# Rescheduling of per-tile work on the GpSimd, Vector and Tensor queues in the hand-synchronised graph-attention kernel

A Trainium2 kernel in raw Bass, reviewed for correctness before it was run.

## The reference

~~~python
import numpy as np
import jax
import jax.numpy as jnp
def _softmax(x, axis=-1):
    return jax.nn.softmax(x, axis=axis)
def _gelu(x):
    return jax.nn.gelu(x, approximate=True)
def _silu(x):
    return jax.nn.silu(x)
def _sigmoid(x):
    return jax.nn.sigmoid(x)
def _layernorm(x, axis=-1, eps=1e-05):
    m = jnp.mean(x, axis=axis, keepdims=True)
    v = jnp.var(x, axis=axis, keepdims=True)
    return (x - m) / jnp.sqrt(v + eps)
def _scatter_add(tgt, idx, src, axis=0):
    return tgt.at[idx].add(src)
def _segment_sum(src, seg, n):
    return jax.ops.segment_sum(src, seg, n)
kernel_name = 'mk_gnn_preln_d1_gnn_r64_18f078'
def setup_inputs(seed: int=0):
    np.random.seed(seed)
    _w = jnp.asarray
    def _rec_inputs():
        import jax
        import jax.numpy as jnp
        _gk = jax.random.key(seed)
        x = -0.0003713 + 1 * jax.random.normal(jax.random.fold_in(_gk, 1), (50000, 256), jnp.float32)
        src = jax.random.randint(jax.random.fold_in(_gk, 2), (12500,), 0, 50000, jnp.int32)
        dst = jnp.minimum((50000 * jax.random.uniform(jax.random.fold_in(_gk, 3), (12500,)) ** 2.0).astype(jnp.int32), 49999)
        _o = jnp.argsort(dst, stable=True)
        src = src[_o]
        dst = dst[_o]
        edge_attr_256 = 9.41057e-06 + 1 * jax.random.normal(jax.random.fold_in(_gk, 11), (12500, 256), jnp.float32)
        return (x, src, dst, edge_attr_256)
    x, src, dst, edge_attr_256 = _rec_inputs()
    def _L0_gnn_setup():
        import jax, jax.numpy as jnp
        import numpy as np
        N, E, NIN, H, C = (50000, 12500, 256, 8, 32)
        HC = H * C
        key = jax.random.key(seed)
        ks = jax.random.split(key, 12)
        s = 0.05
        x = jax.random.normal(ks[0], (N, NIN), dtype=jnp.float32)
        edge_index = jax.random.randint(ks[1], (2, E), 0, N, dtype=jnp.int64)
        edge_attr = jax.random.normal(ks[2], (E, NIN), dtype=jnp.float32)
        Wq = jax.random.normal(ks[3], (NIN, HC), dtype=jnp.float32) * s
        bq = jax.random.normal(ks[4], (HC,), dtype=jnp.float32) * s
        Wk = jax.random.normal(ks[5], (NIN, HC), dtype=jnp.float32) * s
        bk = jax.random.normal(ks[6], (HC,), dtype=jnp.float32) * s
        Wv = jax.random.normal(ks[7], (NIN, HC), dtype=jnp.float32) * s
        bv = jax.random.normal(ks[8], (HC,), dtype=jnp.float32) * s
        We = jax.random.normal(ks[9], (NIN, HC), dtype=jnp.float32) * s
        Ws = jax.random.normal(ks[10], (NIN, HC), dtype=jnp.float32) * s
        bs = jax.random.normal(ks[11], (HC,), dtype=jnp.float32) * s
        return {'x': x, 'edge_index': edge_index, 'edge_attr': edge_attr, 'Wq': Wq, 'bq': bq, 'Wk': Wk, 'bk': bk, 'Wv': Wv, 'bv': bv, 'We': We, 'Ws': Ws, 'bs': bs}
    _L0_gnn_all = _L0_gnn_setup()
    _L0_gnn_in = {k: v for k, v in _L0_gnn_all.items() if k in ('Wq', 'bq', 'Wk', 'bk', 'Wv', 'bv', 'We', 'Ws', 'bs')}
    del _L0_gnn_all
    return {'x': x, 'src': src, 'dst': dst, 'edge_attr_256': edge_attr_256, 'L0_gnn_Wq': _L0_gnn_in['Wq'], 'L0_gnn_bq': _L0_gnn_in['bq'], 'L0_gnn_Wk': _L0_gnn_in['Wk'], 'L0_gnn_bk': _L0_gnn_in['bk'], 'L0_gnn_Wv': _L0_gnn_in['Wv'], 'L0_gnn_bv': _L0_gnn_in['bv'], 'L0_gnn_We': _L0_gnn_in['We'], 'L0_gnn_Ws': _L0_gnn_in['Ws'], 'L0_gnn_bs': _L0_gnn_in['bs']}
def reference(x, src, dst, edge_attr_256, L0_gnn_Wq, L0_gnn_bq, L0_gnn_Wk, L0_gnn_bk, L0_gnn_Wv, L0_gnn_bv, L0_gnn_We, L0_gnn_Ws, L0_gnn_bs):
    import jax
    import jax.numpy as jnp
    def _L0_gnn_ref(x, edge_index, edge_attr, Wq, bq, Wk, bk, Wv, bv, We, Ws, bs):
        import jax, jax.numpy as jnp
        import numpy as np
        N, E, NIN, H, C = (50000, 12500, 256, 8, 32)
        HC = H * C
        src, dst = (edge_index[0], edge_index[1])
        n = x.shape[0]
        q = (x @ Wq + bq).reshape(n, H, C)
        k = (x @ Wk + bk).reshape(n, H, C)
        v = (x @ Wv + bv).reshape(n, H, C)
        e = (edge_attr @ We).reshape(-1, H, C)
        k_j = k[src] + e
        v_j = v[src] + e
        q_i = q[dst]
        alpha = jnp.sum(q_i * k_j, axis=-1) / jnp.sqrt(jnp.float32(C))
        amax = jax.ops.segment_max(alpha, dst, num_segments=n)
        ex = jnp.exp(alpha - amax[dst])
        denom = jax.ops.segment_sum(ex, dst, num_segments=n)
        alpha = ex / denom[dst]
        out = jax.ops.segment_sum(v_j * alpha[:, :, None], dst, num_segments=n)
        out = out.reshape(n, HC)
        out = out + x @ Ws + bs
        return out
    edge_index = jnp.stack([src, dst])
    h = jnp.maximum(_layernorm(x, axis=-1), 0.0)
    x = x + _L0_gnn_ref(h, edge_index, edge_attr_256, L0_gnn_Wq, L0_gnn_bq, L0_gnn_Wk, L0_gnn_bk, L0_gnn_Wv, L0_gnn_bv, L0_gnn_We, L0_gnn_Ws, L0_gnn_bs)
    return x
_drawn_inputs = setup_inputs
def setup_inputs(seed=0):
    import zlib
    import numpy as np
    out = dict(_drawn_inputs(seed))
    spreads = {}
    factors = {'L0_gnn_bq': 8.0, 'L0_gnn_Wk': 3.501, 'L0_gnn_bk': 8.0, 'L0_gnn_bv': 3.217}
    for name, (base, spread) in spreads.items():
        noise = np.random.default_rng([zlib.crc32(name.encode()), seed]).standard_normal(out[name].shape)
        drawn = base * np.exp(spread * noise) if base else spread * noise
        out[name] = jnp.asarray(drawn.astype(out[name].dtype))
    for name, factor in factors.items():
        out[name] = (out[name] * factor).astype(out[name].dtype)
    return out
~~~

## The kernel before

This version passed the check below.

~~~python
from contextlib import ExitStack
import concourse.bass as bass
from concourse import mybir
F32 = mybir.dt.float32
I32 = mybir.dt.int32
BF16 = mybir.dt.bfloat16
ALU = mybir.AluOpType
ACT = mybir.ActivationFunctionType
AX = mybir.AxisListType
P = 128
def build(nc, x, src, dst, edge_attr, Wq, bq, Wk, bk, Wv, bv, We, Ws, bs, out):
    N, D = x.shape
    E = src.shape[0]
    C = 32
    H = D // C
    KC = D // P
    HD = C + 1
    SCALE = float(C) ** -0.5
    EPS = 1e-5
    JT = 4
    GROUP = JT * P
    TILES = -(-E // P)
    FULL = N // GROUP
    REST = N - FULL * GROUP
    RJ = 3
    RP = REST // RJ
    assert FULL == TILES - 1 and RP * RJ == REST and RP <= P and TILES % 2 == 0
    LAST_EDGES = E - (TILES - 1) * P
    PADDED = TILES * P
    PAD_DST = 1 << 16
    SKIP = 1 << 17
    NEG = -3.0e38
    APART = 2.0 ** 110
    assert N < PAD_DST
    dst_table = nc.dram_tensor("dst_table", (PADDED + 2,), F32, kind="Internal").ap()
    src_table = nc.dram_tensor("src_table", (PADDED,), I32, kind="Internal").ap()
    edge_table = nc.dram_tensor("edge_table", (PADDED,), I32, kind="Internal").ap()
    ctx = ExitStack()
    with ctx:
        def sb(name, shape, dt=F32):
            return ctx.enter_context(nc.sbuf_tensor(name, shape, dt))
        def sem(name):
            return ctx.enter_context(nc.semaphore(name))
        def sem2(name):
            return [sem(f"{name}{u}") for u in range(2)]
        w_qs = sb("w_qs", [P, KC, 2 * D])
        w_kv = sb("w_kv", [P, KC, 2 * D])
        w_e = sb("w_e", [P, KC, D])
        ones3 = sb("ones3", [3, P], BF16)
        bias_row = sb("bias_row", [1, 2 * D])
        bias_part = [sb(f"bias_part{k}", [1, 2 * D], BF16) for k in range(3)]
        bias3 = sb("bias3", [3, 2 * D], BF16)
        bs_all = sb("bs_all", [P, D])
        bvs_all = sb("bvs_all", [P, D])
        ident = sb("ident", [P, P])
        minus_half = sb("minus_half", [P, JT + 2])
        last_row = sb("last_row", [P, 1])
        raw_dst = sb("raw_dst", [TILES, P], I32)
        raw_src = sb("raw_src", [TILES, P], I32)
        raw_edge = sb("raw_edge", [TILES, P], I32)
        ends = sb("ends", [1, 2])
        scaled_dst = sb("scaled_dst", [TILES, P])
        table_i = sb("table_i", [TILES, 2, P], I32)
        table_f = sb("table_f", [TILES, 4, P])
        dst_col = sb("dst_col", [P, TILES + 1])
        same_next = sb("same_next", [P, TILES])
        dst_next = sb("dst_next", [P, TILES])
        gather_rows = sb("gather_rows", [P, TILES, 3], I32)
        scatter_rows = sb("scatter_rows", [P, TILES], I32)
        x_in = [sb(f"x_in{u}", [P, JT, D]) for u in range(2)]
        x_bs = [sb(f"x_bs{u}", [P, JT, D]) for u in range(2)]
        y_out = [sb(f"y_out{u}", [P, JT, D]) for u in range(2)]
        normed = [sb(f"normed{u}", [P, JT, D]) for u in range(2)]
        hT = [sb(f"hT{j}", [P, 2, KC, P]) for j in range(2)]
        rows_now = [sb(f"rows_now{u}", [P, 3], I32) for u in range(2)]
        x_src = [sb(f"x_src{u}", [P, D]) for u in range(2)]
        x_dst = [sb(f"x_dst{u}", [P, D]) for u in range(2)]
        e_in = [sb(f"e_in{u}", [P, D]) for u in range(2)]
        dst_row = [sb(f"dst_row{u}", [P, P + 2]) for u in range(2)]
        edge_normed = [sb(f"edge_normed{u}", [P, 2, D]) for u in range(2)]
        bn = sb("bn", [P, JT + 2, 6])
        stats = [sb(f"stats{u}", [P, JT + 2, 2]) for u in range(2)]
        var_eps = sb("var_eps", [P, JT + 2])
        shift = [sb(f"shift{u}", [P, JT + 2]) for u in range(2)]
        rstd = [sb(f"rstd{u}", [P, JT + 2]) for u in range(2)]
        hT_edge = sb("hT_edge", [P, 2, KC, P])
        eT = sb("eT", [P, KC, P])
        e_sb = sb("e_sb", [P, D])
        q_sb = sb("q_sb", [P, D])
        k_sb = sb("k_sb", [P, D])
        qk = sb("qk", [P, D])
        v_sb = sb("v_sb", [P, D])
        alpha = sb("alpha", [P, H])
        breaks = sb("breaks", [H, P + 1])
        run_max = [sb(f"run_max{u}", [H, P]) for u in range(2)]
        seg_max = sb("seg_max", [H, P])
        rise = sb("rise", [H, 1])
        below = sb("below", [P, H])
        weighted = sb("weighted", [P, H, HD])
        same = [sb(f"same{u}", [P, P]) for u in range(2)]
        carry_to = [sb(f"carry_to{u}", [P, P]) for u in range(2)]
        fade = sb("fade", [P, H])
        sums_sb = sb("sums_sb", [P, H, HD])
        carried = sb("carried", [P, H, HD])
        recip = sb("recip", [P, H])
        attn = sb("attn", [P, D])
        final = sb("final", [P, TILES, D])
        SLOTS = 7
        scatter_now = sb("scatter_now", [P, SLOTS], I32)
        assert TILES % SLOTS == 0 and SLOTS <= 2 * JT
        def staged(slot):
            return x_bs[slot // JT][:, slot % JT, :]
        def bank(name):
            return ctx.enter_context(nc.psum_tensor(name, [P, 512], F32))
        ps_hT_edge = bank("ps_hT_edge")
        ps_hT = bank("ps_hT")
        ps_y = [bank(f"ps_y{j}") for j in range(2)]
        ps_sums_bank = bank("ps_sums")
        ps_qs = bank("ps_qs")
        ps_kv = bank("ps_kv")
        ps_e = bank("ps_e")
        ps_sums = ps_sums_bank[:, 0:H * HD]
        ps_alphaT = ps_e[0:H, 0:P]
        ps_seg_max = ps_e[:, P:P + H]
        ps_rise = ps_e[:, P + H:P + 2 * H]
        ps_eT = ps_e[:, 0:D]
        ps_ev = ps_e[:, D:2 * D]
        ps_tab = ps_qs
        s_weights = sem("weights_loaded")
        s_bias = sem("biases_loaded")
        s_bias_in = sem("bias_row_loaded")
        s_bias_cut = sem("bias_parts_ready")
        s_bias3 = sem("bias3_ready")
        s_bvs = sem("bvs_ready")
        s_const = sem("const_ready")
        s_fill = sem("padding_filled")
        s_raw = sem("raw_indices_loaded")
        s_iota = sem("edge_numbers_ready")
        s_scaled = sem("scaled_dst_ready")
        s_tables = sem("tables_written")
        s_tab_in = sem("tables_loaded")
        s_tab_f = sem("tables_float")
        s_tab_T = sem("tables_transposed")
        s_cols = sem("index_columns_ready")
        s_same_next = sem("same_next_ready")
        s_x = sem2("x_arrived")
        s_row = sem2("dst_row_arrived")
        s_gath = sem2("gathered")
        s_store = sem2("y_stored")
        s_rows_now = sem("rows_now_ready")
        s_bn = sem("bn_ready")
        s_stats = sem("stats_ready")
        s_var = sem("var_eps_ready")
        s_rstd = sem("rstd_ready")
        s_shift = sem("shift_ready")
        s_norm = sem("normed_ready")
        s_edgeT = sem("edge_rows_transposed")
        s_eT = sem("edge_attr_transposed")
        s_nodeT = sem("node_rows_transposed")
        s_hT_edge = sem("hT_edge_ready")
        s_eTs = sem("eT_ready")
        s_hT = sem("hT_ready")
        s_proj = sem("projected")
        s_mm = sem("node_products_done")
        s_xbs = sem("x_bs_ready")
        s_y = sem("y_ready")
        s_e = sem("e_ready")
        s_q = sem("q_ready")
        s_k = sem("k_ready")
        s_qk = sem("qk_ready")
        s_v = sem("v_ready")
        s_part = sem("final_part_ready")
        s_alpha = sem("alpha_ready")
        s_break = sem("breaks_ready")
        s_same = sem("same_ready")
        s_alphaT = sem("alpha_transposed")
        s_run = sem("run_max_ready")
        s_seg = sem("seg_max_ready")
        s_rise = sem("rise_ready")
        s_back = sem("seg_max_back")
        s_below = sem("below_ready")
        s_exp = sem("exp_ready")
        s_fade = sem("fade_ready")
        s_weighted = sem("weighted_ready")
        s_carried = sem("carried_ready")
        s_sums = sem("sums_done")
        s_sums_sb = sem("sums_sb_ready")
        s_recip = sem("recip_ready")
        s_attn = sem("attn_ready")
        s_final = sem("final_ready")
        s_staged = sem("staged_ready")
        s_scat = [sem(f"scattered{k}") for k in range(SLOTS)]
        s_held = sem("waits_held")
        def nodes(n_is_last):
            return (RP, RJ) if n_is_last else (P, JT)
        def wait(eng, s, value):
            if isinstance(value, int) and value <= 0:
                return
            eng.wait_ge(s, value)
        def hold(eng):
            eng.sem_inc(s_held, 1)
        def loop(body, first_peeled=1, last_peeled=1):
            pairs = TILES // 2
            for i in range(first_peeled):
                for u in range(2):
                    body(2 * i + u, i, u)
            yield first_peeled, pairs - last_peeled
            for i in range(pairs - last_peeled, pairs):
                for u in range(2):
                    body(2 * i + u, i, u)
        def run(eng, body, first_peeled=1, last_peeled=1):
            for lo, hi in loop(body, first_peeled, last_peeled):
                with eng.Fori(lo, hi) as i:
                    for u in range(2):
                        body(i * 2 + u, i, u)
        x_groups = x[0:FULL * GROUP, :].rearrange("(g p j) d -> g p j d", p=P, j=JT)
        out_groups = out[0:FULL * GROUP, :].rearrange("(g p j) d -> g p j d", p=P, j=JT)
        x_rest = x[FULL * GROUP:N, :].rearrange("(p j) d -> p j d", j=RJ)
        out_rest = out[FULL * GROUP:N, :].rearrange("(p j) d -> p j d", j=RJ)
        block = ctx.enter_context(nc.Block())
        @block.sync
        def _(sp):
            def load_x(n, u):
                if isinstance(n, int) and n == FULL:
                    sp.dma_start(x_in[u][0:RP, 0:RJ, :], x_rest).then_inc(s_x[u], 16)
                else:
                    sp.dma_start(x_in[u][:, :, :], x_groups[n]).then_inc(s_x[u], 16)
            def load_row(n, u):
                sp.dma_start(dst_row[u][:, :], dst_table[bass.ds(n * P, P + 2)].partition_broadcast(P))\
                    .then_inc(s_row[u], 16)
            def store_y(n, u):
                if isinstance(n, int) and n == FULL:
                    sp.dma_start(out_rest, y_out[u][0:RP, 0:RJ, :]).then_inc(s_store[u], 16)
                else:
                    sp.dma_start(out_groups[n], y_out[u][:, :, :]).then_inc(s_store[u], 16)
            sp.wait_ge(s_fill, 4)
            full = (TILES - 1) * P
            for raw, given in ((raw_dst, dst), (raw_src, src)):
                sp.dma_start(raw[0:TILES - 1, :], given[0:full].rearrange("(t p) -> t p", p=P))\
                    .then_inc(s_raw, 16)
                sp.dma_start(raw[TILES - 1:TILES, 0:LAST_EDGES],
                             given[full:E].rearrange("(t p) -> t p", t=1)).then_inc(s_raw, 16)
            load_x(0, 0)
            load_x(1, 1)
            sp.wait_ge(s_raw, 64)
            sp.wait_ge(s_iota, 1)
            sp.wait_ge(s_scaled, 1)
            for table, raw in ((dst_table[1:PADDED + 1], scaled_dst), (src_table, raw_src),
                               (edge_table, raw_edge)):
                sp.dma_start(table.rearrange("(t p) -> t p", p=P), raw[:, :]).then_inc(s_tables, 16)
            sp.dma_start(dst_table[0:1].rearrange("(t p) -> t p", t=1), ends[:, 0:1]).then_inc(s_tables, 16)
            sp.dma_start(dst_table[PADDED + 1:PADDED + 2].rearrange("(t p) -> t p", t=1), ends[:, 1:2])\
                .then_inc(s_tables, 16)
            sp.wait_ge(s_tables, 80)
            for to, table in ((table_f[:, 0, :], dst_table[1:PADDED + 1]),
                              (table_f[:, 1, :], dst_table[2:PADDED + 2]),
                              (table_i[:, 0, :], src_table), (table_i[:, 1, :], edge_table)):
                sp.dma_start(to, table.rearrange("(t p) -> t p", p=P)).then_inc(s_tab_in, 16)
            load_row(0, 0)
            load_row(1, 1)
            for c in range(KC):
                for w, given in ((w_e[:, c, :], We), (w_qs[:, c, 0:D], Wq), (w_qs[:, c, D:2 * D], Ws),
                                 (w_kv[:, c, 0:D], Wk), (w_kv[:, c, D:2 * D], Wv)):
                    sp.dma_start(w, given[c * P:(c + 1) * P, :]).then_inc(s_weights, 16)
            def step(n, i, u):
                last = isinstance(n, int) and n == FULL
                if not (isinstance(n, int) and n + 2 > FULL):
                    sp.wait_ge(s_norm, n * 3 + 3)
                    hold(sp)
                    sp.wait_ge(s_xbs, n + 1)
                    hold(sp)
                    load_x(n + 2, u)
                    sp.wait_ge(s_same, n + 1)
                    hold(sp)
                    load_row(n + 2, u)
                sp.wait_ge(s_y, n * 2 + 2)
                hold(sp)
                store_y(n, u)
            run(sp, step, first_peeled=0, last_peeled=2)
            for u in range(2):
                sp.wait_ge(s_store[u], 16 * (TILES // 2))
        @block.gpsimd
        def _(pool):
            pool.memset(raw_dst[:, :], PAD_DST).then_inc(s_fill, 1)
            pool.memset(raw_src[:, :], 0).then_inc(s_fill, 1)
            pool.memset(ends[:, 0:1], -APART).then_inc(s_fill, 1)
            pool.memset(ends[:, 1:2], (PAD_DST + 1) * APART).then_inc(s_fill, 1)
            pool.iota(raw_edge[:, :], pattern=[[1, P]], base=0, channel_multiplier=P).then_inc(s_iota, 1)
            pool.memset(ident[:, :], 0.0).then_inc(s_const, 1)
            pool.memset(last_row[:, :], 1.0).then_inc(s_const, 1)
            pool.memset(minus_half[:, :], -0.5).then_inc(s_const, 1)
            pool.memset(sums_sb[:, :, :], 0.0).then_inc(s_const, 1)
            pool.wait_ge(s_const, 4)
            pool.affine_select(out=ident[:, :], in_=ident[:, :], compare_op=ALU.not_equal, fill=1.0,
                               base=0, pattern=[[-1, P]], channel_multiplier=1).then_inc(s_const, 1)
            pool.affine_select(out=last_row[:, :], in_=last_row[:, :], compare_op=ALU.is_ge, fill=0.0,
                               base=-(P - 1), pattern=[[0, 1]], channel_multiplier=1).then_inc(s_const, 1)
            pool.wait_ge(s_bias, 32)
            pool.tensor_tensor(bvs_all[:, :], bvs_all[:, :], bs_all[:, :], ALU.add).then_inc(s_bvs, 1)
            def rstd_of(n, u):
                pool.wait_ge(s_stats, n + 1)
                hold(pool)
                pool.tensor_scalar(var_eps[:, :], stats[u][:, :, 1], EPS, None, ALU.add).then_inc(s_var, 1)
                pool.wait_ge(s_var, n + 1)
                pool.tensor_tensor(rstd[u][:, :], var_eps[:, :], minus_half[:, :], ALU.pow)\
                    .then_inc(s_rstd, 1)
            def gather(n, i, u):
                pool.tensor_copy(rows_now[u][:, :], gather_rows[:, n, :]).then_inc(s_rows_now, 1)
                pool.wait_ge(s_rows_now, n + 1)
                hold(pool)
                for k, (to, table, count) in enumerate(((x_src[u], x, N), (x_dst[u], x, N),
                                                        (e_in[u], edge_attr, E))):
                    pool.indirect_dma_start(
                        out=to[:, :], out_offset=None, in_=table[:, :],
                        in_offset=bass.IndirectOffsetOnAxis(ap=rows_now[u][:, k:k + 1], axis=0),
                        bounds_check=count - 1, oob_is_err=False).then_inc(s_gath[u], 16)
            def x_and_bias(n, i, u):
                p, j = nodes(isinstance(n, int) and n == FULL)
                pool.wait_ge(s_x[u], i * 16 + 16)
                wait(pool, s_y, n * 2 - 2)
                pool.tensor_tensor(x_bs[u][0:p, 0:j, :], x_in[u][0:p, 0:j, :],
                                   bs_all[0:p, :].unsqueeze(1).to_broadcast([p, j, D]), ALU.add)\
                    .then_inc(s_xbs, 1)
            def carry(m, u):
                pool.wait_ge(s_fade, m + 1)
                wait(pool, s_sums_sb, m)
                pool.tensor_tensor(carried[:, :, :], sums_sb[:, :, :],
                                   fade[:, :].unsqueeze(2).to_broadcast([P, H, HD]), ALU.mult)\
                    .then_inc(s_carried, 1)
            def finish(m):
                pool.wait_ge(s_attn, m + 1)
                pool.wait_ge(s_part, m + 1)
                pool.tensor_tensor(final[:, m, :], final[:, m, :], attn[:, :], ALU.add).then_inc(s_final, 1)
            def step(n, i, u):
                first = isinstance(n, int) and n == 0
                last = isinstance(n, int) and n == TILES - 1
                if not first:
                    carry(n - 1, 1 - u)
                if not last:
                    rstd_of(n + 1, 1 - u)
                x_and_bias(n, i, u)
                if not (isinstance(n, int) and n + 2 > TILES - 1):
                    pool.wait_ge(s_norm, n * 3 + 1)
                    pool.wait_ge(s_eT, n + 1)
                    pool.wait_ge(s_part, n + 1)
                    gather(n + 2, i + 1, u)
                if not first:
                    finish(n - 1)
            pool.wait_ge(s_cols, 3)
            gather(0, 0, 0)
            gather(1, 0, 1)
            rstd_of(0, 0)
            run(pool, step)
            carry(TILES - 1, 1)
            finish(TILES - 1)
            for u in range(2):
                pool.wait_ge(s_store[u], 16 * (TILES // 2))
            with pool.Fori(0, TILES // SLOTS) as i:
                for k in range(SLOTS):
                    pool.wait_ge(s_staged, i * SLOTS + (k + 1))
                    hold(pool)
                    pool.indirect_dma_start(
                        out=out[:, :],
                        out_offset=bass.IndirectOffsetOnAxis(ap=scatter_now[:, k:k + 1], axis=0),
                        in_=staged(k), in_offset=None,
                        bounds_check=N - 1, oob_is_err=False).then_inc(s_scat[k], 16)
            for k in range(SLOTS):
                pool.wait_ge(s_scat[k], 16 * (TILES // SLOTS))
        @block.scalar
        def _(act):
            for b, given in ((bs_all, bs), (bvs_all, bv)):
                act.dma_start(b[:, :], given.partition_broadcast(P)).then_inc(s_bias, 16)
            for k, given in enumerate((bq, bk)):
                act.dma_start(bias_row[:, k * D:(k + 1) * D], given.rearrange("(a b) -> a b", a=1))\
                    .then_inc(s_bias_in, 16)
            act.wait_ge(s_bias_cut, 6)
            for k in range(3):
                act.dma_start(bias3[k:k + 1, :], bias_part[k][:, :]).then_inc(s_bias3, 16)
            def exps(m, u):
                act.wait_ge(s_below, m + 1)
                act.activation(weighted[:, :, C], below[:, :], ACT.Exp, scale=SCALE).then_inc(s_exp, 1)
                act.wait_ge(s_back, m + 1)
                act.activation(fade[:, :], ps_rise, ACT.Exp, scale=-SCALE).then_inc(s_fade, 1)
            def normalise_edges(n, u):
                act.wait_ge(s_shift, n + 1)
                wait(act, s_edgeT, n - 1)
                for k, rows in enumerate((x_src[u], x_dst[u])):
                    done = act.activation(edge_normed[u][:, k, :], rows[:, :], ACT.Relu,
                                          scale=rstd[u][:, k:k + 1], bias=shift[u][:, k:k + 1])
                done.then_inc(s_norm, 1)
            def normalise_nodes(n, u):
                p, tiles = nodes(isinstance(n, int) and n == FULL)
                wait(act, s_nodeT, n * 2 - 2)
                for j in range(JT):
                    if j < tiles:
                        done = act.activation(normed[u][0:p, j, :], x_in[u][0:p, j, :], ACT.Relu,
                                              scale=rstd[u][0:p, 2 + j:3 + j],
                                              bias=shift[u][0:p, 2 + j:3 + j])
                    if j % 2:
                        done.then_inc(s_norm, 1)
            def node_hT(n, j):
                act.wait_ge(s_nodeT, n * 2 + j + 1)
                wait(act, s_mm, n * 2 + j - 1)
                p, tiles = nodes(isinstance(n, int) and n == FULL)
                count = min(2, tiles - 2 * j)
                act.activation(hT[j][:, 0:count, :, 0:p],
                               ps_hT[:, :].rearrange("a (t c p) -> a t c p", t=2, c=KC)[:, 0:count, :, 0:p],
                               ACT.Copy).then_inc(s_hT, 1)
            def keep_sums(m):
                act.wait_ge(s_sums, m + 1)
                wait(act, s_attn, m)
                act.activation(sums_sb[:, :, :], ps_sums.rearrange("p (h c) -> p h c", c=HD),
                               ACT.Copy).then_inc(s_sums_sb, 1)
            def step(n, i, u):
                first = isinstance(n, int) and n == 0
                act.wait_ge(s_edgeT, n + 1)
                wait(act, s_proj, n * 3)
                act.activation(hT_edge[:, :, :, :],
                               ps_hT_edge[:, :].rearrange("a (t c p) -> a t c p", t=2, c=KC),
                               ACT.Copy).then_inc(s_hT_edge, 1)
                if not first:
                    exps(n - 1, 1 - u)
                node_hT(n, 0)
                act.wait_ge(s_proj, n * 3 + 1)
                wait(act, s_qk, n)
                act.activation(q_sb[:, :], ps_qs[:, 0:D], ACT.Copy).then_inc(s_q, 1)
                act.wait_ge(s_eT, n + 1)
                act.activation(eT[:, :, :], ps_eT.rearrange("a (c p) -> a c p", c=KC), ACT.Copy)\
                    .then_inc(s_eTs, 1)
                act.wait_ge(s_proj, n * 3 + 3)
                wait(act, s_v, n)
                act.activation(e_sb[:, :], ps_ev, ACT.Copy).then_inc(s_e, 1)
                node_hT(n, 1)
                last = isinstance(n, int) and n == TILES - 1
                if not last:
                    normalise_edges(n + 1, 1 - u)
                if not first:
                    keep_sums(n - 1)
                if not last:
                    normalise_nodes(n + 1, 1 - u)
            normalise_edges(0, 0)
            normalise_nodes(0, 0)
            run(act, step)
            exps(TILES - 1, 1)
            keep_sums(TILES - 1)
        @block.vector
        def _(dve):
            dve.memset(ones3[:, :], 1.0).then_inc(s_bias_cut, 1)
            dve.wait_ge(s_bias_in, 32)
            for k in range(3):
                if k:
                    dve.wait_ge(s_bias_cut, 2 * k)
                    dve.tensor_tensor(bias_row[:, :], bias_row[:, :], bias_part[k - 1][:, :], ALU.subtract)\
                        .then_inc(s_bias_cut, 1)
                    dve.wait_ge(s_bias_cut, 2 * k + 1)
                dve.tensor_copy(bias_part[k][:, :], bias_row[:, :]).then_inc(s_bias_cut, 1)
            dve.wait_ge(s_raw, 64)
            dve.tensor_scalar(scaled_dst[:, :], raw_dst[:, :], APART, None, ALU.mult).then_inc(s_scaled, 1)
            dve.wait_ge(s_tab_in, 64)
            dve.tensor_copy(table_f[:, 2:4, :], table_i[:, :, :]).then_inc(s_tab_f, 1)
            dve.wait_ge(s_tab_T, 1)
            cols = ps_tab[:, 0:4 * TILES].rearrange("p (k t) -> p k t", k=4)
            dve.memset(dst_col[:, 0:1], -APART)
            dve.tensor_copy(dst_col[:, 1:TILES + 1], cols[:, 0, :]).then_inc(s_same_next, 1)
            dve.tensor_copy(dst_next[:, :], cols[:, 1, :]).then_inc(s_same_next, 1)
            dve.tensor_copy(gather_rows[:, :, 0], cols[:, 2, :]).then_inc(s_cols, 1)
            dve.tensor_scalar(gather_rows[:, :, 1], cols[:, 0, :], 1 / APART, float(N - 1), ALU.mult, ALU.min)\
                .then_inc(s_cols, 1)
            dve.tensor_scalar(gather_rows[:, :, 2], cols[:, 3, :], float(E - 1), None, ALU.min)\
                .then_inc(s_cols, 1)
            dve.wait_ge(s_same_next, 2)
            dve.tensor_tensor(same_next[:, :], dst_col[:, 1:TILES + 1], dst_next[:, :], ALU.is_equal)\
                .then_inc(s_same_next, 1)
            dve.wait_ge(s_same_next, 3)
            dve.scalar_tensor_tensor(out=dst_next[:, :], in0=same_next[:, :], scalar=SKIP * APART,
                                     in1=dst_col[:, 1:TILES + 1], op0=ALU.mult, op1=ALU.add)\
                .then_inc(s_same_next, 1)
            dve.wait_ge(s_same_next, 4)
            dve.tensor_scalar(scatter_rows[:, :], dst_next[:, :], 1 / APART, None, ALU.mult)\
                .then_inc(s_cols, 1)
            def statistics(n, i, u):
                p, tiles = nodes(isinstance(n, int) and n == FULL)
                dve.wait_ge(s_gath[u], i * 48 + 48)
                dve.wait_ge(s_x[u], i * 16 + 16)
                dve.bn_stats(bn[:, 0, :], x_src[u][:, :])
                done = dve.bn_stats(bn[:, 1, :], x_dst[u][:, :])
                for j in range(tiles):
                    done = dve.bn_stats(bn[0:p, 2 + j, :], x_in[u][0:p, j, :])
                done.then_inc(s_bn, 1)
                dve.wait_ge(s_bn, n + 1)
                hold(dve)
                for j in range(JT + 2):
                    done = dve.bn_aggr(stats[u][:, j, :], bn[:, j, :])
                done.then_inc(s_stats, 1)
            def shifts(n, u):
                dve.wait_ge(s_rstd, n + 1)
                dve.scalar_tensor_tensor(out=shift[u][:, :], in0=stats[u][:, :, 0], scalar=-1.0,
                                         in1=rstd[u][:, :], op0=ALU.mult, op1=ALU.mult)\
                    .then_inc(s_shift, 1)
            def y_add(n, i, u, j):
                p, tiles = nodes(isinstance(n, int) and n == FULL)
                count = min(2, tiles - 2 * j)
                dve.wait_ge(s_mm, n * 2 + j + 1)
                if j == 0:
                    dve.wait_ge(s_xbs, n + 1)
                    if not (isinstance(i, int) and i == 0):
                        dve.wait_ge(s_store[u], i * 16)
                dve.tensor_tensor(y_out[u][0:p, 2 * j:2 * j + count, :],
                                  ps_y[j][0:p, 0:count * D].rearrange("p (t d) -> p t d", d=D),
                                  x_bs[u][0:p, 2 * j:2 * j + count, :], ALU.add).then_inc(s_y, 1)
            def head_dim(ap):
                return ap.rearrange("p (h c) -> p h c", c=C)
            def scores(n, i, u, more):
                dve.wait_ge(s_gath[u], i * 48 + 48)
                dve.wait_ge(s_q, n + 1)
                dve.tensor_tensor(final[:, n, :], ps_qs[:, D:2 * D], x_dst[u][:, :], ALU.add)\
                    .then_inc(s_part, 1)
                if more:
                    shifts(n + 1, 1 - u)
                dve.wait_ge(s_proj, n * 3 + 2)
                dve.wait_ge(s_e, n + 1)
                dve.tensor_tensor(k_sb[:, :], ps_kv[:, 0:D], e_sb[:, :], ALU.add).then_inc(s_k, 1)
                wait(dve, s_weighted, n)
                dve.tensor_tensor(v_sb[:, :], ps_kv[:, D:2 * D], e_sb[:, :], ALU.add).then_inc(s_v, 1)
                dve.wait_ge(s_k, n + 1)
                dve.tensor_tensor(qk[:, :], q_sb[:, :], k_sb[:, :], ALU.mult).then_inc(s_qk, 1)
                dve.wait_ge(s_qk, n + 1)
                dve.tensor_reduce(out=alpha[:, :], in_=head_dim(qk[:, :]), op=ALU.add, axis=AX.X)\
                    .then_inc(s_alpha, 1)
            def segments(n, i, u):
                dve.wait_ge(s_row[u], i * 16 + 16)
                row = dst_row[u]
                dve.tensor_tensor(breaks[:, :], row[0:H, 0:P + 1], row[0:H, 1:P + 2], ALU.subtract)\
                    .then_inc(s_break, 1)
                dve.tensor_scalar(carry_to[u][96:P, :], row[96:P, 1:P + 1], dst_col[96:P, bass.ds(n, 1)],
                                  last_row[96:P, :], ALU.is_equal, ALU.mult)
                dve.tensor_scalar(same[u][:, :], row[:, 1:P + 1], dst_col[:, bass.ds(n + 1, 1)], None,
                                  ALU.is_equal).then_inc(s_same, 1)
            def maxima(n, i, u):
                first = isinstance(n, int) and n == 0
                dve.wait_ge(s_break, n + 1)
                dve.wait_ge(s_alphaT, n + 1)
                before = 0.0 if first else run_max[1 - u][:, P - 1:P]
                dve.tensor_tensor_scan(run_max[u][:, :], breaks[:, 0:P], ps_alphaT, before,
                                       ALU.add, ALU.max).then_inc(s_run, 1)
                dve.wait_ge(s_run, n + 1)
                dve.tensor_tensor_scan(seg_max[:, ::-1], breaks[:, P:0:-1], run_max[u][:, ::-1], NEG,
                                       ALU.add, ALU.max).then_inc(s_seg, 1)
                dve.wait_ge(s_seg, n + 1)
                dve.tensor_scalar(rise[:, :], seg_max[:, 0:1], before, 0.0, ALU.subtract, ALU.max)\
                    .then_inc(s_rise, 1)
            def weigh(m):
                dve.wait_ge(s_exp, m + 1)
                dve.wait_ge(s_v, m + 1)
                dve.tensor_tensor(weighted[:, :, 0:C], head_dim(v_sb[:, :]),
                                  weighted[:, :, C:HD].to_broadcast([P, H, C]), ALU.mult)\
                    .then_inc(s_weighted, 1)
            def divide(m):
                sums = sums_sb[:, :, :]
                dve.wait_ge(s_sums_sb, m + 1)
                dve.reciprocal(recip[:, :], sums[:, :, C]).then_inc(s_recip, 1)
                dve.wait_ge(s_recip, m + 1)
                wait(dve, s_final, m)
                dve.tensor_tensor(head_dim(attn[:, :]), sums[:, :, 0:C],
                                  recip[:, :].unsqueeze(2).to_broadcast([P, H, C]), ALU.mult)\
                    .then_inc(s_attn, 1)
            def step(n, i, u):
                first = isinstance(n, int) and n == 0
                last = isinstance(n, int) and n == TILES - 1
                back = i if u else i - 1
                ahead = i + 1 if u else i
                if not first:
                    dve.wait_ge(s_back, n)
                    dve.tensor_tensor(below[:, :], alpha[:, :], ps_seg_max, ALU.subtract)\
                        .then_inc(s_below, 1)
                    y_add(n - 1, back, 1 - u, 1)
                if not last:
                    statistics(n + 1, ahead, 1 - u)
                if not first:
                    weigh(n - 1)
                segments(n, i, u)
                scores(n, i, u, not last)
                y_add(n, i, u, 0)
                maxima(n, i, u)
                if not first:
                    divide(n - 1)
            statistics(0, 0, 0)
            shifts(0, 0)
            run(dve, step)
            m = TILES - 1
            dve.wait_ge(s_back, m + 1)
            dve.tensor_tensor(below[:, :], alpha[:, :], ps_seg_max, ALU.subtract).then_inc(s_below, 1)
            y_add(m, TILES // 2 - 1, 1, 1)
            weigh(m)
            divide(m)
            dve.wait_ge(s_bvs, 1)
            dve.wait_ge(s_final, TILES)
            for u in range(2):
                dve.wait_ge(s_store[u], 16 * (TILES // 2))
            def stage(i, k):
                if not isinstance(i, int):
                    dve.wait_ge(s_scat[k], i * 16)
                t = i * SLOTS + k
                dve.tensor_tensor(staged(k), final[:, t, :], bvs_all[:, :], ALU.add)
                dve.tensor_copy(scatter_now[:, k:k + 1], scatter_rows[:, bass.ds(t, 1)]).then_inc(s_staged, 1)
            for k in range(SLOTS):
                stage(0, k)
            with dve.Fori(1, TILES // SLOTS) as i:
                for k in range(SLOTS):
                    stage(i, k)
        @block.tensor
        def _(pe):
            pe.wait_ge(s_const, 6)
            pe.wait_ge(s_tab_f, 1)
            for k in range(4):
                done = pe.transpose(ps_tab[:, k * TILES:(k + 1) * TILES], table_f[:, k, :],
                                    ident[0:TILES, 0:TILES])
            done.then_inc(s_tab_T, 1)
            pe.wait_ge(s_weights, 16 * 5 * KC)
            pe.wait_ge(s_bias3, 48)
            pe.wait_ge(s_cols, 4)
            def chunk(c):
                return slice(c * P, (c + 1) * P)
            def edge_transposes(n, i, u):
                pe.wait_ge(s_norm, n * 3 + 1)
                wait(pe, s_hT_edge, n)
                for k in range(2):
                    for c in range(KC):
                        at = (k * KC + c) * P
                        done = pe.transpose(ps_hT_edge[:, at:at + P], edge_normed[u][:, k, chunk(c)],
                                            ident[:, :])
                done.then_inc(s_edgeT, 1)
            def attr_transposes(n, i, u):
                pe.wait_ge(s_gath[u], i * 48 + 48)
                wait(pe, s_below, n)
                wait(pe, s_fade, n)
                for c in range(KC):
                    done = pe.transpose(ps_eT[:, c * P:(c + 1) * P], e_in[u][:, chunk(c)], ident[:, :])
                done.then_inc(s_eT, 1)
            def node_transposes(n, i, u, j):
                p, tiles = nodes(isinstance(n, int) and n == FULL)
                pe.wait_ge(s_norm, n * 3 + 2 + j)
                wait(pe, s_hT, n * 2 + j)
                for k in range(min(2, tiles - 2 * j)):
                    for c in range(KC):
                        at = (k * KC + c) * P
                        done = pe.transpose(ps_hT[:, at:at + p], normed[u][0:p, 2 * j + k, chunk(c)],
                                            ident[0:p, 0:p])
                done.then_inc(s_nodeT, 1)
            def node_products(n, i, u, j):
                p, tiles = nodes(isinstance(n, int) and n == FULL)
                pe.wait_ge(s_hT, n * 2 + j + 1)
                wait(pe, s_y, n * 2 + j - 1)
                for k in range(min(2, tiles - 2 * j)):
                    for c in range(KC):
                        done = pe.matmul(ps_y[j][0:p, k * D:(k + 1) * D], hT[j][:, k, c, 0:p],
                                         w_qs[:, c, D:2 * D], start=c == 0, stop=c == KC - 1)
                done.then_inc(s_mm, 1)
            def project_dst(n):
                pe.wait_ge(s_hT_edge, n + 1)
                wait(pe, s_part, n)
                for c in range(KC):
                    pe.matmul(ps_qs[:, :], hT_edge[:, 1, c, :], w_qs[:, c, :], start=c == 0, stop=False)
                pe.matmul(ps_qs[:, 0:D], ones3[:, :], bias3[:, 0:D], start=False, stop=True)\
                    .then_inc(s_proj, 1)
            def project_src(n):
                wait(pe, s_v, n)
                for c in range(KC):
                    pe.matmul(ps_kv[:, :], hT_edge[:, 0, c, :], w_kv[:, c, :], start=c == 0, stop=False)
                pe.matmul(ps_kv[:, 0:D], ones3[:, :], bias3[:, D:2 * D], start=False, stop=True)\
                    .then_inc(s_proj, 1)
            def project_attr(n):
                pe.wait_ge(s_eTs, n + 1)
                for c in range(KC):
                    done = pe.matmul(ps_ev, eT[:, c, :], w_e[:, c, :], start=c == 0, stop=c == KC - 1)
                done.then_inc(s_proj, 1)
            def segment_sums(m, u):
                pe.wait_ge(s_weighted, m + 1)
                pe.wait_ge(s_carried, m + 1)
                pe.wait_ge(s_same, m + 1)
                wait(pe, s_sums_sb, m)
                flat = "p h c -> p (h c)"
                pe.matmul(ps_sums, same[u][:, :], weighted[:, :, :].rearrange(flat), start=True, stop=False)
                pe.matmul(ps_sums, carry_to[u][96:P, :], carried[96:P, :, :].rearrange(flat),
                          start=False, stop=True).then_inc(s_sums, 1)
            def step(n, i, u):
                first = isinstance(n, int) and n == 0
                edge_transposes(n, i, u)
                node_transposes(n, i, u, 0)
                project_dst(n)
                attr_transposes(n, i, u)
                project_src(n)
                project_attr(n)
                node_transposes(n, i, u, 1)
                node_products(n, i, u, 0)
                if not first:
                    segment_sums(n - 1, 1 - u)
                pe.wait_ge(s_e, n + 1)
                pe.wait_ge(s_alpha, n + 1)
                pe.transpose(ps_alphaT, alpha[:, :], ident[:, :]).then_inc(s_alphaT, 1)
                node_products(n, i, u, 1)
                pe.wait_ge(s_rise, n + 1)
                hold(pe)
                pe.transpose(ps_seg_max, seg_max[:, :], ident[0:H, 0:H])
                pe.matmul(ps_rise, rise[:, 0:1].to_broadcast([H, P]), ident[0:H, 0:H],
                          start=True, stop=True).then_inc(s_back, 1)
            run(pe, step)
            segment_sums(TILES - 1, 1)
_INS = ["x", "src", "dst", "edge_attr_256", "L0_gnn_Wq", "L0_gnn_bq", "L0_gnn_Wk", "L0_gnn_bk",
        "L0_gnn_Wv", "L0_gnn_bv", "L0_gnn_We", "L0_gnn_Ws", "L0_gnn_bs"]
def kernel(**inputs):
    import numpy as _np
    import concourse.bacc as _bacc
    from concourse import mybir as _mybir
    from concourse.bass_utils import run_bass_kernel_spmd as _run
    nc = _bacc.Bacc("TRN2", target_bir_lowering=False, num_devices=1)
    arrays, args = {}, []
    for name in _INS:
        a = _np.ascontiguousarray(inputs[name])
        arrays[f"in_{name}"] = a
        args.append(nc.dram_tensor(f"in_{name}", a.shape, _mybir.dt.from_np(a.dtype), kind="ExternalInput").ap())
    args.append(nc.dram_tensor("out_rows", inputs["x"].shape, _mybir.dt.float32, kind="ExternalOutput").ap())
    build(nc, *args)
    r = _run(nc, [arrays], core_ids=[0])
    return r.results[0]["out_rows"]
~~~

## The change

The change shortens the critical path from one tile to the next without changing any arithmetic. The Tensor engine transposes the next tile's normalised edge rows between the two halves of the current tile's second node product, so the Scalar engine can start the next tile sooner. The Vector engine releases the query/skip PSUM bank earlier by adding the skip part before it builds the segment masks. On GpSimd, `finish` is rotated to the top of the following step, and `x_and_bias` goes before `rstd_of`.

~~~diff
--- before.py
+++ after.py
@@ -333,25 +333,26 @@
                 pool.tensor_tensor(final[:, m, :], final[:, m, :], attn[:, :], ALU.add).then_inc(s_final, 1)
             def step(n, i, u):
                 first = isinstance(n, int) and n == 0
                 last = isinstance(n, int) and n == TILES - 1
+                if not (isinstance(n, int) and n < 2):
+                    finish(n - 2)
                 if not first:
                     carry(n - 1, 1 - u)
+                x_and_bias(n, i, u)
                 if not last:
                     rstd_of(n + 1, 1 - u)
-                x_and_bias(n, i, u)
                 if not (isinstance(n, int) and n + 2 > TILES - 1):
                     pool.wait_ge(s_norm, n * 3 + 1)
                     pool.wait_ge(s_eT, n + 1)
                     pool.wait_ge(s_part, n + 1)
                     gather(n + 2, i + 1, u)
-                if not first:
-                    finish(n - 1)
             pool.wait_ge(s_cols, 3)
             gather(0, 0, 0)
             gather(1, 0, 1)
             rstd_of(0, 0)
             run(pool, step)
+            finish(TILES - 2)
             carry(TILES - 1, 1)
             finish(TILES - 1)
             for u in range(2):
                 pool.wait_ge(s_store[u], 16 * (TILES // 2))
@@ -510,12 +511,8 @@
                                   x_bs[u][0:p, 2 * j:2 * j + count, :], ALU.add).then_inc(s_y, 1)
             def head_dim(ap):
                 return ap.rearrange("p (h c) -> p h c", c=C)
             def scores(n, i, u, more):
-                dve.wait_ge(s_gath[u], i * 48 + 48)
-                dve.wait_ge(s_q, n + 1)
-                dve.tensor_tensor(final[:, n, :], ps_qs[:, D:2 * D], x_dst[u][:, :], ALU.add)\
-                    .then_inc(s_part, 1)
                 if more:
                     shifts(n + 1, 1 - u)
                 dve.wait_ge(s_proj, n * 3 + 2)
                 dve.wait_ge(s_e, n + 1)
@@ -577,8 +574,12 @@
                 if not last:
                     statistics(n + 1, ahead, 1 - u)
                 if not first:
                     weigh(n - 1)
+                dve.wait_ge(s_gath[u], i * 48 + 48)
+                dve.wait_ge(s_q, n + 1)
+                dve.tensor_tensor(final[:, n, :], ps_qs[:, D:2 * D], x_dst[u][:, :], ALU.add)\
+                    .then_inc(s_part, 1)
                 segments(n, i, u)
                 scores(n, i, u, not last)
                 y_add(n, i, u, 0)
                 maxima(n, i, u)
@@ -620,9 +621,9 @@
             pe.wait_ge(s_bias3, 48)
             pe.wait_ge(s_cols, 4)
             def chunk(c):
                 return slice(c * P, (c + 1) * P)
-            def edge_transposes(n, i, u):
+            def edge_transposes(n, u):
                 pe.wait_ge(s_norm, n * 3 + 1)
                 wait(pe, s_hT_edge, n)
                 for k in range(2):
                     for c in range(KC):
@@ -646,13 +647,15 @@
                         at = (k * KC + c) * P
                         done = pe.transpose(ps_hT[:, at:at + p], normed[u][0:p, 2 * j + k, chunk(c)],
                                             ident[0:p, 0:p])
                 done.then_inc(s_nodeT, 1)
-            def node_products(n, i, u, j):
+            def node_products(n, i, u, j, between=None):
                 p, tiles = nodes(isinstance(n, int) and n == FULL)
                 pe.wait_ge(s_hT, n * 2 + j + 1)
                 wait(pe, s_y, n * 2 + j - 1)
                 for k in range(min(2, tiles - 2 * j)):
+                    if k and between:
+                        between()
                     for c in range(KC):
                         done = pe.matmul(ps_y[j][0:p, k * D:(k + 1) * D], hT[j][:, k, c, 0:p],
                                          w_qs[:, c, D:2 * D], start=c == 0, stop=c == KC - 1)
                 done.then_inc(s_mm, 1)
@@ -684,9 +687,8 @@
                 pe.matmul(ps_sums, carry_to[u][96:P, :], carried[96:P, :, :].rearrange(flat),
                           start=False, stop=True).then_inc(s_sums, 1)
             def step(n, i, u):
                 first = isinstance(n, int) and n == 0
-                edge_transposes(n, i, u)
                 node_transposes(n, i, u, 0)
                 project_dst(n)
                 attr_transposes(n, i, u)
                 project_src(n)
@@ -697,14 +699,16 @@
                     segment_sums(n - 1, 1 - u)
                 pe.wait_ge(s_e, n + 1)
                 pe.wait_ge(s_alpha, n + 1)
                 pe.transpose(ps_alphaT, alpha[:, :], ident[:, :]).then_inc(s_alphaT, 1)
-                node_products(n, i, u, 1)
+                last = isinstance(n, int) and n == TILES - 1
+                node_products(n, i, u, 1, None if last else lambda: edge_transposes(n + 1, 1 - u))
                 pe.wait_ge(s_rise, n + 1)
                 hold(pe)
                 pe.transpose(ps_seg_max, seg_max[:, :], ident[0:H, 0:H])
                 pe.matmul(ps_rise, rise[:, 0:1].to_broadcast([H, P]), ident[0:H, 0:H],
                           start=True, stop=True).then_inc(s_back, 1)
+            edge_transposes(0, 0)
             run(pe, step)
             segment_sums(TILES - 1, 1)
 _INS = ["x", "src", "dst", "edge_attr_256", "L0_gnn_Wq", "L0_gnn_bq", "L0_gnn_Wk", "L0_gnn_bk",
         "L0_gnn_Wv", "L0_gnn_bv", "L0_gnn_We", "L0_gnn_Ws", "L0_gnn_bs"]
~~~

## The check

The check is the build for the chip, then a run in the instruction-level simulator with its race detector on. The run must end, and the outputs must be finite and agree with the reference within bounds. The ways it can end:

A. it passes
B. a data race: two accesses to the same memory (SBUF, PSUM or DRAM) that nothing orders, a PSUM bank conflict among them
C. a semaphore race: a wait that different increments can meet, or an increment or clear that is not ordered with a wait and can change what the wait sees
D. deadlock or hang: instructions wait on each other for ever, whether the build finds the cycle, the simulator stops, or the run times out
E. NaN or inf turns up in an output or on the way
F. wrong values: finite, but they differ from the reference by more than the check allows
G. a read of memory that was never written or still holds another tile's data, or an access out of bounds
H. the build refuses the kernel: no space, an operand or instruction that the hardware rules do not allow, or a check of the builder such as low-precision accumulation
I. the chip stops the program with an error

## The review, before the run

Sizes: E = 12500 gives TILES = 98, or 49 pairs. FULL = 97 and the last node group is 112 × 3. On the GpSimd, Scalar, Vector and Tensor queues the first and last pairs are peeled, so tiles 0, 1, 96 and 97 arrive as Python ints.

**Tensor queue, the least trusted place.** `edge_transposes(n + 1, 1 - u)` now runs before the second `s_mm` of tile n and before `s_back` n+1. A deadlock needs its wait, `s_norm` ≥ 3n+4, to depend on one of those.
- That increment is `normalise_edges(n+1)` in Scalar step n. It follows `node_hT(n,1)`, which needs only `s_nodeT` 2n+2 and `s_mm` ≥ 2n, both already issued.
- It also needs `s_shift` n+2, from Vector step n. That follows `s_q` n+1 and `s_rstd` n+2.
- `s_rstd` n+2 needs `s_stats` n+2, `carry(n-1)` (`s_fade` n, from `s_back` n) and `x_and_bias(n)` (`s_y` ≥ 2n-2).
- Nothing in the chain reaches `s_mm` 2n+2, `s_rise` n+1 or `s_back` n+1, so there is no cycle.

**Trip counts.** Tile 0 is transposed before `run(pe, step)`. Steps 0..96 call `between` once each, because they have four node subtiles and k reaches 1. Step 97 has only k = 0 and is passed `None`. That makes 98 `s_edgeT` increments, as Scalar expects.

**Buffers around the move.**
- `ps_hT_edge`: the copy of tile n is complete by `wait(pe, s_hT_edge, n)`, called with n+1.
- `edge_normed[1-u]`: its rewrite waits for `s_edgeT` ≥ n, which means the transposes of tile n-1 are done.
- `hT_edge`: the Scalar copy still waits for `s_proj` ≥ 3n+3, so the weaker meaning of `s_edgeT` costs nothing.
- `weighted[:, :, C]` and `fade`: rewrites are gated by `s_below` and `s_back`, not by `s_edgeT`. `s_back` n+1 still follows `segment_sums(n-1)`, which waited for `s_carried` n.
- `ps_y[1]`: the k = 0 accumulation group is closed by `stop=c == KC - 1` before the transposes, and they write a different bank. The Trainium skill's PSUM page makes interleaved groups dangerous only within one bank and quadrant.

**Vector queue.** The skip add still waits for `s_gath[u]` and `s_q` n+1, so the Scalar read of `ps_qs` is over. `project_dst(n+1)` waits for `s_part` n+1. `gather(n+2)` waits for `s_part` n+1 before overwriting `x_dst[u]`. Users of the masks and `dst_row` wait for `s_same`, so none relied on `s_part` implying `segments`. Rewriting `same[u]` and `carry_to[u]` is ordered by `s_back` n, after `segment_sums(n-2)`. Delaying `s_same` behind `s_q` closes no cycle: tile n's inputs were loaded two steps earlier.

**GpSimd queue.** `finish(n - 2)` at the top of step n is the same stream position as the old `finish(n-1)` at the end of the previous step. It runs for 0..95 in the loop, then 96 and 97 after it, so `s_final` reaches 98. In the tail, `finish(96)` precedes `carry(97)`, so `divide(97)` gets its `s_final` ≥ 97.

The real swap is `x_and_bias` ahead of `rstd_of`. `x_bs[u]` is protected by `wait(pool, s_y, n * 2 - 2)`, which covers both adds of tile n-2. `x_in[u]` is protected by `s_x`, and its reload waits for `s_xbs` n+1. `var_eps` and `rstd` are safe through `s_stats` n+2, since Vector already waited for `s_rstd` n+1 and for the Scalar work of tile n-1.

**DMA semaphores.** Each `s_gath[u]` waiter finishes before the next gather: statistics through `s_norm`, attribute transposes through `s_eT`, and the skip add through `s_part`. `s_x`, `s_row` and `s_store` keep their guards.

**Bank `ps_e`.** Its order is unchanged: `s_below`/`s_fade`, `s_eTs`, `s_e`, then `s_rise`.

**Shapes and numerics.** Operands, dtypes and each tile's arithmetic are identical. `edge_transposes` no longer takes `i` and does not use it. The closure is called immediately, so it sees the right `n` and `u`.

Residual doubt is the unstated purpose of `hold`, though every existing hold keeps its own wait.

Chances: A 90%, B 3%, C 1.5%, D 3%, E 0.5%, F 0.8%, G 0.5%, H 0.5%, I 0.2%.

Forecast: A

## The result

The version passed the check.

## An earlier try

An earlier version of this change deadlocked:

~~~text
DeadlockException: Deadlock detected!
simulate(): machine quiescent with 6 timeline(s) still parked — deadlock:
  core 0 I-133: parked on SemWait { wait: SyncWait { sync_type: semaphore, id: 140, ant_name: Some("x_bs_ready"), wait_mode: sem_ge_reg, wait_value: None, wait_reg: Some("SP_tmp_101") }, receive_overhead_ns: 0 }
  core 0 I-1441: parked on SemWait { wait: SyncWait { sync_type: semaphore, id: 160, ant_name: Some("carried_ready"), wait_mode: sem_ge_imm, wait_value: Some(1), wait_reg: None }, receive_overhead_ns: 12 }
  core 0 I-262: parked on SemWait { wait: SyncWait { sync_type: semaphore, id: 164, ant_name: Some("attn_ready"), wait_mode: sem_ge_imm, wait_value: Some(1), wait_reg: None }, receive_overhead_ns: 8 }
  core 0 I-563: parked on SemWait { wait: SyncWait { sync_type: semaphore, id: 130, ant_name: Some("shift_ready"), wait_mode: sem_ge_imm, wait_value: Some(3), wait_reg: None }, receive_overhead_ns: 4 }
  core 0 I-875: parked on SemWait { wait: SyncWait { sync_type: semaphore, id: 129, ant_name: Some("rstd_ready"), wait_mode: sem_ge_imm, wait_value: Some(3), wait_reg: None }, receive_overhead_ns: 7 }
[cut]
~~~

From that version to this one:

~~~diff
--- before.py
+++ after.py
@@ -334,8 +334,9 @@
             def step(n, i, u):
                 first = isinstance(n, int) and n == 0
                 last = isinstance(n, int) and n == TILES - 1
+                if not (isinstance(n, int) and n < 2):
+                    finish(n - 2)
                 if not first:
-                    finish(n - 1)
                     carry(n - 1, 1 - u)
                 x_and_bias(n, i, u)
                 if not last:
@@ -350,6 +351,7 @@
             gather(1, 0, 1)
             rstd_of(0, 0)
             run(pool, step)
+            finish(TILES - 2)
             carry(TILES - 1, 1)
             finish(TILES - 1)
             for u in range(2):
~~~

## Which parts matter

Each of these was run through the same check:

- the change without its part at lines 337 to 341 (from `if not first:`) of the kernel before: deadlocked ("DeadlockException: Deadlock detected! / simulate(): machine quiescent with 9 timeline(s) still parked — deadlock: /   core 0 I-120: parked on SemWait { wait: SyncWait { sync_type: semaphore, id: 141, ant_name: Some("y_ready"), wait_mode: sem_ge_reg, wait_value: None, wait_reg: Some("SP_tmp_117") }, receive_overhead_ns: 0 }")
- the change without its part at lines 347 to 354 (from `if not first:`) of the kernel before: failed with a data race ("RaceCondition: Single-core race (core 0) / READ(final) without proper synchronization with prior op WRITE(final) which is Pool instruction #43, but this READ is only synchronized with Pool instructions through #39. / Prior Instruction I-287 :  PL TensorTensor wait:S[final_part_ready]>=1 out=[dt.float32@final_set:[[25088, 128], [1, 256]]] in=[dt.float32@final_set:[[25088, 128], [1, 256]], dt.float32@attn_set:[[256, 128], [1, 256]]] op=AluOpType.add  update:S[final_ready]++1")
- the change without its part at lines 514 to 581 (from `dve.wait_ge(s_gath[u], i * 48 + 48)`) of the kernel before: passed the check

## Why

The placement of `finish` decides whether this kernel runs, and the earlier try isolates it. The rest was argued from the code and passed as a whole.

**GpSimd order.** `finish(n - 2)` at the top of step n is the same stream position as the old `finish(n - 1)` at the end of step n-1. `finish(m)` waits for `s_attn` m+1, which `divide(m)` raises at the end of Vector step m+1. By the top of GpSimd step n, `carry(n-2)` and `rstd_of(n)` have already been issued in step n-1. Vector step n-1 needs both to reach `divide(n-2)`.

**The earlier try.** It ran `finish(n - 1)` ahead of `carry(n - 1, 1 - u)`, and it differs from the passing version only there and in the tail call `finish(TILES - 2)`, which it did not need.
- The printed `attn_ready` >= 1 is m = 0, so it is `finish(0)` in GpSimd step 1. In code order it stands before `carry(0)` and `rstd_of(2)`.
- The printed `rstd_ready` >= 3 is `shifts(2)` in Vector step 1. In code order it stands before `divide(0)`, the source of the first `s_attn`. GpSimd waits for Vector and Vector waits for GpSimd.
- A second loop is printed too. `carried_ready` >= 1 is `segment_sums(0)`, waiting for `carry(0)`, while `divide(0)` needs those sums through `keep_sums(0)`.

**Both halves of the move are needed.**
- Without the new call at the top, nothing raises `s_final` before the tail. `divide(1)`, in Vector step 2, waits for `s_final` >= 1. `carry(2)` in GpSimd step 3 needs `s_fade` 3, which follows `s_below` 3 from Vector step 3, so GpSimd cannot reach the tail. The run deadlocked; the printed line shows only the `y_ready` wait, and the rest is read from the code. That run also undid the swap of `x_and_bias` and `rstd_of`.
- Without removal of the old call, `finish` runs twice for tiles 0 to 95; that run also lacked the tail `finish(TILES - 2)`. The prior write in the race carries `final_part_ready` >= 1, so it is `finish(0)`. The reader is not named; the repeated `finish(0)`, the next call in the GpSimd stream, fits.
- The tail `finish(TILES - 2)` brings `s_final` to 97, which `divide(97)` needs. Dropping that line alone was not run, but by the code it would hang.

**Tensor queue.** `edge_transposes(n + 1, 1 - u)` waits for `s_norm` 3n+4, raised by `normalise_edges(n+1)` in Scalar step n. That stands after `node_hT(n, 1)`, which needs `s_nodeT` 2n+2 and `s_mm` 2n, and the Tensor engine issued both earlier. It also needs `s_shift` n+2, which Vector raises before `maxima(n)`. Nothing in the chain needs `s_mm` 2n+2 or `s_back` n+1. Had the call been placed before `node_transposes(n, i, u, 1)`, the two engines would wait on each other (not run).

**Weaker `s_edgeT`.** It no longer implies that all of the previous tile's Tensor work is done. The copy into `hT_edge` keeps `wait(act, s_proj, n * 3)`. Rewrites of `weighted[:, :, C]` and `fade` are held by `s_below` and `s_back`. Scalar step n-1 has also waited for `s_proj` 3n before its copy into `e_sb`, so that wait repeats a guard already passed.

**PSUM.** `ps_hT_edge` is guarded by `wait(pe, s_hT_edge, n)`. It is a different bank from `ps_y[1]`, whose first half is closed by `stop=c == KC - 1` before the transposes.

**Skip add.** With it back in `scores` the check also passed, so the pass does not depend on this part. In its new place it keeps both waits, and the bank and `x_dst` are still released through `s_part`.

**Not settled.** The Tensor move and the swap of `x_and_bias` with `rstd_of` were not run alone. No run shows a time.

## On a chip

No chip run and no timing is shown, so whether the new order is faster is open. The Tensor queue now waits for `s_norm` in the middle of a node product, and a late Scalar engine would delay that product's second half, `s_mm` and everything behind it. The order comes from the code; the size of the delay rests on nothing shown.

## The review in hindsight

The forecast was right. The deciding step was "`finish(n - 2)` at the top of step n is the same stream position as the old `finish(n-1)`", followed by the count of `s_final` to 98. The runs show that this is where the change stands or falls: one trip earlier it deadlocks, with the new call missing it deadlocks, and with both calls present it races.

There is one real gap. In the search for a cycle, the review lists what `s_rstd` n+2 needs as `s_stats`, `carry(n-1)` and `x_and_bias(n)`. It leaves out `finish(n-2)`, which also stands before `rstd_of(n+1)` in GpSimd step n and waits for `s_attn` n-1. That call is harmless, since `divide(n-2)` belongs to Vector step n-1, but the same kind of wait closed the loop in the earlier try. The Tensor queue was named the least trusted place, while the runs with a printed failure all concern `finish`.

## What to carry to other kernels

When a wait is moved to the top of an in-order queue's step, list everything that now stands behind it and check that the awaited engine needs none of it for that same trip. A consumer rotated across a loop edge into the following step must shift its index by one and gain its tail call, and the old call must go: here half a rotation deadlocked or raced. Compare the flattened instruction streams of the two versions, because a rotation that looks like a move may leave the order unchanged.
